# A change to a kernel

A Trainium2 kernel in raw Bass. Each change is traced through the code before it is run; then its result is given, and at the end why.

## The inputs

From the reference program:

~~~python
kernel_name = 'mk_perceiver_d1_seqx_r2_5db698'
~~~

The reference program's inputs, by name, type and shape:

~~~text
x: float32 [8, 128, 512]
ctx_1024: float32 [8, 2048, 512]
mask_BxS2_bk1: bool [8, 2048]
L0_xattn_Wq: float32 [512, 1024]
L0_xattn_Wkv: float32 [512, 2048]
L0_xattn_Wo: float32 [1024, 512]
L0_xattn_bo: float32 [512]
L0_attn_w_cq: float32 [512, 96]
L0_attn_g_qnorm: float32 [96]
L0_attn_w_dq_nope: float32 [96, 512]
L0_attn_w_dq_rope: float32 [96, 1024]
L0_attn_w_ckv: float32 [512, 32]
L0_attn_g_kvnorm: float32 [32]
L0_attn_w_dk_nope: float32 [32, 512]
L0_attn_w_dv: float32 [32, 512]
L0_attn_w_krope: float32 [512, 64]
L0_attn_w_imp: float32 [512, 1]
L0_attn_w_selk: float32 [512, 1536]
L0_attn_w_selv: float32 [512, 512]
L0_attn_w_wink: float32 [512, 1536]
L0_attn_w_winv: float32 [512, 512]
L0_attn_w_gate: float32 [512, 3]
L0_attn_w_proj: float32 [512, 512]
L0_ffn_Wq: float32 [512, 512]
L0_ffn_Wk_c: float32 [512, 128]
L0_ffn_Wv_c: float32 [512, 128]
L0_ffn_Wk: float32 [128, 512]
L0_ffn_Wv: float32 [128, 512]
L0_ffn_Wo: float32 [512, 512]
L0_ffn_W_shared_in: float32 [512, 2048]
L0_ffn_W_shared_out: float32 [1024, 512]
L0_ffn_W1_shared: float32 [512, 2048]
L0_ffn_W2_experts: float32 [8, 1024, 512]
L0_ffn_Wg_gate: float32 [512, 2]
L0_ffn_We_gate: float32 [512, 8]
L0_ffn_group_bias: float32 [2]
L0_ffn_expert_bias: float32 [8]
L0_ffn_norm1_w: float32 [512]
L0_ffn_norm2_w: float32 [512]
~~~

## The kernel

This version passes the check below. Parts that the changes do not touch are left out, as marked.

~~~python
from contextlib import ExitStack
import numpy as np
import concourse.bass as bass
from concourse import mybir
F32 = mybir.dt.float32
F32R = mybir.dt.float32r
I32 = mybir.dt.int32
U8 = mybir.dt.uint8
ALU = mybir.AluOpType
ACT = mybir.ActivationFunctionType
AX = mybir.AxisListType
P = 128
B = 8
D = 512
KC = D // P
TOK = B * P
M = 2048
H = 16
# ... lines 19 to 21 left out
BLK = 512
# ... lines 23 to 31 left out
NOPE, ROPE, VH = 32, 64, 32
QK = NOPE + ROPE
QL, KVL = 96, 32
NEG = -3.0e38
RMS_EPS = 1e-6
class Chain:
    def __init__(self, eng, sem, i, length):
        self.eng, self.sem, self.i, self.length, self.n = eng, sem, i, length, 0
    def link(self, ins):
        self.n += 1
        ins.then_inc(self.sem, 1)
        self.eng.wait_ge(self.sem, self.i * self.length + self.n)
    def end(self):
        assert self.n == self.length, self.n
def rsqrt_cols(v, c, y, x, tmp):
    c.link(v.tensor_scalar(tmp.bitcast(I32), x.bitcast(I32), 1, None, ALU.arith_shift_right))
    c.link(v.tensor_scalar(y.bitcast(I32), tmp.bitcast(I32), -1, RSQRT_GUESS, ALU.mult, ALU.add))
    for n in range(3):
        c.link(v.tensor_tensor(tmp, y, y, ALU.mult))
        c.link(v.tensor_tensor(tmp, tmp, x, ALU.mult))
        c.link(v.tensor_scalar(tmp, tmp, -0.5, 1.5, ALU.mult, ALU.add))
        c.link(v.tensor_tensor(y, y, tmp, ALU.mult))
def moments(v, c, out, x, stats, carry):
    c.link(v.bn_stats(stats, x))
    v.tensor_copy(carry, stats[:, 0:1])
    c.link(v.bn_aggr(out, stats))
# ... lines 58 to 64 left out
def flat(ap):
    return ap.rearrange("p k f -> p (k f)")
# ... lines 67 to 69 left out
        sb = lambda n, s, d=F32: ctx.enter_context(nc.sbuf_tensor("qa_" + n, s, d))
        sem = lambda n: ctx.enter_context(nc.semaphore("qa_" + n))
        QR = 3
        I = sb("ident", [P, P])
        WQ_hi = sb("wq_hi", [P, KC, INNER], F32R)
        WQ_lo = sb("wq_lo", [P, KC, INNER], F32R)
        X = sb("x", [P, B, D])
        XT_hi = sb("xt_hi", [P, KC, TOK], F32R)
        XT_lo = sb("xt_lo", [P, KC, TOK], F32R)
        stats = sb("stats", [P, 6])
        mom = sb("mom", [P, B, 2])
        rs = sb("rs", [P, 3, B])
# ... lines 82 to 87 left out
        vchain, normed, turned, xt_hi, xt_lo = sem("vchain"), sem("normed"), sem("turned"), sem("xt_hi_done"), sem("xt_lo_done")
        q_done, hi_done, lo_done, q_out = sem("q_done"), sem("hi_done"), sem("lo_done"), [sem(f"out{n}") for n in range(QR)]
        GROUPS = [(c, t) for t in range(2) for c in range(PAIRS)]
        NQ = len(GROUPS)
# ... lines 92 to 94 left out
        raw = lambda n: flat(RAW[:, n % 2])
# ... lines 96 to 173 left out
            def split(n):
                a.wait_ge(raw_in[n % 2], raw_value(n))
                for hi, _, src in parts_of(n):
                    last = a.copy(hi, src)
                last.then_inc(hi_split, 1)
# ... lines 179 to 221 left out
        sb = lambda n, s, d=F32: ctx.enter_context(nc.sbuf_tensor(n, s, d))
        sem = lambda n: ctx.enter_context(nc.semaphore(n))
# ... lines 224 to 264 left out
        AHEAD = [(K, 0), (K, 1), (V, 0), (V, 1)]
# ... lines 266 to 591 left out
G4 = 4
# ... lines 593 to 598 stand in the diff
        out.append((RAW[:, :, at:at + n], w.rearrange("(k p) n -> p k n", p=P)[:, :, bass.ds(g * n, n)]))
        at += n
    return out
# ... lines 602 to 617 stand in the diff
        OT_hi = sb("ot_hi", [P, 2, INNER], F32R)
# ... lines 619 to 629 stand in the diff
        def done(n):
            if n not in sems:
# ... lines 632 to 650 stand in the diff
                sp.dma_start(OT[:, b % 2], o_t[b].rearrange("c p t -> p c t")).then_inc(loaded[b % 2], 16)
            def load_x(b):
                sp.dma_start(X[:, b % 2, :], x[b]).then_inc(x_in[b % 2], 16)
            sp.dma_start(BO[:], bo.partition_broadcast(P)).then_inc(bo_in, 16)
# ... lines 655 to 662 stand in the diff
                sp.dma_start(dst, src).then_inc(const_in, 16)
# ... lines 664 to 675 left out
            sp.wait_ge(prefetched, 16 * len(prefetch))
            for par in range(2):
# ... lines 678 to 684 stand in the diff
                    g.wait_ge(ot_hi, b + 1)
                    if b == 1:
                        g.wait_ge(ot_lo, 1)
                    g.tensor_tensor(OT_lo[:, par], flat(OT[:, par]), OT_hi[:, par].bitcast(F32), ALU.subtract).then_inc(ot_lo, 1)
                if b == 0:
# ... lines 690 to 698 stand in the diff
                if b >= 2:
                    a.wait_ge(loaded[b % 2], 16 * (b // 2))
                    a.wait_ge(xo_done, b - 1)
                a.copy(OT_hi[:, b % 2], flat(OT[:, b % 2])).then_inc(ot_hi, 1)
            split(0)
            split(1)
            for k in STEPS:
                if k + 2 < B:
                    split(k + 2)
                if 0 <= k - 1 < B:
                    b = k - 1
                    a.wait_ge(x_turned, b + 1)
                    a.copy(XT_hi[:, :, b * P:(b + 1) * P], bank(2 + b % 2).rearrange("p (k f) -> p k f", k=KC)).then_inc(xt_hi, 1)
# ... lines 712 to 721 stand in the diff
            link = c.link
            v.wait_ge(ot_hi, 1)
            v.tensor_tensor(OT_lo[:, 0], flat(OT[:, 0]), OT_hi[:, 0].bitcast(F32), ALU.subtract).then_inc(ot_lo, 1)
            for k in STEPS:
# ... lines 726 to 737 left out
                if 0 <= k - 1 < B:
                    b = k - 1
                    v.wait_ge(xt_hi, b + 1)
                    s_ = slice(b * P, (b + 1) * P)
                    v.tensor_tensor(XT_lo[:, :, s_], bank(2 + b % 2).rearrange("p (k f) -> p k f", k=KC), XT_hi[:, :, s_].bitcast(F32),
                                    ALU.subtract).then_inc(xt_lo, 1)
# ... lines 744 to 782 stand in the diff
                if k < B:
# ... lines 784 to 793 left out
                if 0 <= k - 1 < B:
# ... lines 795 to 802 left out
                    mm.then_inc(x_turned, 1)
                if 0 <= k - 2 < B:
# ... lines 805 to 811 stand in the diff
                    for kk in range(KC):
                        for n, xt in enumerate((XT_lo, XT_hi)):
# ... lines 814 to 833 stand in the diff
        W_hi, W_lo = WA
        PW_hi, PW_lo = (flat(w[:])[:, 0:KC * D] for w in WA)
# ... lines 836 to 838 left out
        T4 = sb("t4", [P, B, 4, G4, QK])
# ... lines 840 to 847 stand in the diff
        ps = ctx.enter_context(nc.psum_tensor("a_ps", [P, 8 * 512], F32))
        bank = lambda n, w=512, rows=P: ps[0:rows, n * 512:n * 512 + w]
        sem = lambda n: ctx.enter_context(nc.semaphore("a_" + n))
# ... lines 851 to 857 stand in the diff
        s_done, s_read, s_maxed, s_shifted, s_expd, rec_done, s_scaled, pv_done, o_read = (sem(n) for n in
# ... lines 859 to 864 stand in the diff
        index = {u: n for n, u in enumerate(RING)}
# ... lines 866 to 884 left out
        def _(sp):
# ... lines 886 to 893 left out
            load_dq(0)
# ... lines 895 to 901 stand in the diff
                else:
                    load_w(g + 1)
                    sp.wait_ge(vv_done, B * (g + 1))
                    load_dq(g + 1)
# ... lines 906 to 911 stand in the diff
                each = lambda t: t.unsqueeze(2).broadcast_to([P, 12, P])
# ... lines 913 to 922 left out
        def _(a):
            def split(n):
                a.wait_ge(w_in, 64 * n)
                for c0, c1 in PARTS:
                    a.copy(W_hi[:, :, c0:c1], RAW[:, :, c0:c1]).then_inc(w_hi_done, 1)
            def copy_keys(g, b):
                a.wait_ge(ks_done, B * g + b + 1)
# ... lines 930 to 938 stand in the diff
                    for n, at in ((1, 0), (2, GV), (0, 3 * GV)):
                        a.copy(V3[:, b, n], heads(vb[:, at:at + GV], G4)).then_inc(vv_copied, 1)
# ... lines 941 to 958 left out
        def _(v):
            def split(n):
                for m, (c0, c1) in enumerate(PARTS):
                    v.wait_ge(w_hi_done, 3 * n - 3 + m + 1)
# ... lines 963 to 972 stand in the diff
# ... lines 973 to 975 left out
                    H_ = ROPE // 2
# ... lines 977 to 1008 left out
        def _(t):
# ... lines 1010 to 1016 left out
            def keys(g, b):
                if b >= 2:
                    t.wait_ge(ks_copied, B * g + b - 1)
                dense(bank(b % 2, GK), b, 0, GK).then_inc(ks_done, 1)
# ... lines 1021 to 1030 stand in the diff
                    if b >= 2:
                        t.wait_ge(q_copied, 2 * (B * g + b - 1))
# ... lines 1033 to 1040 stand in the diff
                t.wait_ge(roped, B * (g + 1))
# ... lines 1042 to 1093 left out
        sb = lambda n, s, d=F32: ctx.enter_context(nc.sbuf_tensor("p_" + n, s, d))
        I = sb("ident", [P, P])
        W_hi, W_lo = (flat(w[:])[:, 0:KC * D].rearrange("p (k f) -> p k f", k=KC) for w in WA)
# ... lines 1097 to 1099 left out
        X1 = sb("x1", [P, B, D])
        X2 = sb("x2", [P, 4, D])
        stats = sb("stats", [P, 6])
        mom = sb("mom", [P, B, 2])
        rs = sb("rs", [P, 3, 2])
        ps = ctx.enter_context(nc.psum_tensor("p_ps", [P, 8 * 512], F32))
        bank = lambda n: ps[:, n * 512:(n + 1) * 512]
        sem = lambda n: ctx.enter_context(nc.semaphore("p_" + n))
        ident_in, wc_in, wq_in, wc_hi_done, wc_lo_done, vchain = (sem(n) for n in ("ident_in", "wc_in", "wq_in", "wc_hi_done", "wc_lo_done", "vchain"))
        x1_in = [sem(f"x1_in{b}") for b in range(B)]
        x2_out = [sem(f"x2_out{n}") for n in range(4)]
        ot_hi, ot_lo, y_done, x2_done, normed, x_turned, xt_hi, xt_lo = (sem(n) for n in
            ("ot_hi_done", "ot_lo_done", "y_done", "x2_done", "normed", "x_turned", "xt_hi", "xt_lo"))
        block = ctx.enter_context(nc.Block())
        HB = B // 2
        STEPS = range(HB + 2)
# ... lines 1116 to 1178 left out
            def turn(n, b):
                for j in range(KC):
                    mm = t.transpose(bank(n)[:, j * P:(j + 1) * P], ROWS[:, b, j * P:(j + 1) * P], I[:])
                return mm
# ... lines 1183 to 1201 left out
META_W = 16
GROUPS_E, EPG = 2, 4
E_ALL = GROUPS_E * EPG
def rms_scale(v, c, y, out, weight, stats, col):
    moments(v, c, col[:, 0:2], y, stats, col[:, 5:6])
    c.link(v.scalar_tensor_tensor(out=col[:, 2:3], in0=col[:, 0:1], scalar=col[:, 0:1], in1=col[:, 1:2], op0=ALU.mult, op1=ALU.add))
# ... lines 1208 to 1214 stand in the diff
        sb = lambda n, s, d=F32: ctx.enter_context(nc.sbuf_tensor("g_" + n, s, d))
        HALF = 512
        NL = GROUPS_E + E_ALL
        I = sb("ident", [P, P])
        ROPE_T = sb("rope", [P, 2, P])
        BIAS = sb("bias", [P, NL])
        N1 = sb("n1", [P, D])
        WG = sb("wg", [P, KC, NL])
# ... lines 1223 to 1232 stand in the diff
        QT = sb("qt", [P, KC, TOK])
        KT_ = sb("kt", [P, KC, TOK])
        V = sb("v", [P, B, D])
        PT = sb("pt", [P, H, P])
        R = flat(PT[:]).rearrange("p (r s f) -> p r s f", r=2, s=2)
        S = (sb("s", [P, H, P])[:], RAW[:].rearrange("p k (h f) -> p (k h) f", f=P), CT[:].rearrange("p a (h f) -> p (a h) f", f=P))
        mx = sb("mx", [P, 2, H])
        sm = sb("sm", [P, 2, H])
# ... lines 1241 to 1247 stand in the diff
        bank = lambda n, w=512: ps[:, n * 512:n * 512 + w]
# ... lines 1249 to 1252 left out
        sems = {n: ctx.enter_context(nc.semaphore("g_" + n)) for n in names}
        (const_in, wkv_in, wo_in, wq_hi_done, wq_lo_done, swapped, k_swapped, vchain,
         c_done, ct_copied, two_done, multiplied, roped, v_done, v_copied,
         s_done, maxed, s_expd, p_turned, pt_copied, pv_done, scaled, ot_hi, ot_lo, y_done, y_read, xf_done, f_turned, xt_hi,
         xt_lo, logits_done, lt_copied, logits_turned, logits_read, wg_hi_done, wg_lo_done, halved, summed, rec_done, prefetched) = (sems[n] for n in names)
# ... lines 1258 to 1264 stand in the diff
        @block.sync
        def _(sp):
# ... lines 1267 to 1269 left out
            pieces = ((I[:], ident), (ROPE_T[:], rope_t),
# ... lines 1271 to 1303 left out
        def _(a):
# ... lines 1305 to 1313 left out
            for k in STEPS:
# ... lines 1315 to 1333 left out
                if at(k - 2):
                    b = k - 2
                    a.wait_ge(pv_done, b + 1)
# ... lines 1337 to 1346 stand in the diff
        @block.vector
        def _(v):
# ... lines 1349 to 1367 left out
            for k in STEPS:
# ... lines 1369 to 1373 left out
                if at(k - 1):
                    b = k - 1
                    v.wait_ge(halved, 2 * (b + 1))
# ... lines 1377 to 1386 stand in the diff
                if at(k - 3):
# ... lines 1388 to 1399 stand in the diff
            v.wait_ge(logits_read, 1)
        @block.tensor
        def _(t_):
# ... lines 1403 to 1432 left out
            def turn(out, src):
                for j in range(KC):
                    mm = t_.transpose(out[:, j * P:(j + 1) * P], src[:, j * P:(j + 1) * P], I[:])
                return mm
            def turn_weights(b, n):
# ... lines 1438 to 1445 stand in the diff
            for k in STEPS:
# ... lines 1447 to 1476 left out
                if at(k - 3):
# ... lines 1478 to 1480 left out
                    if b:
                        t_.wait_ge(y_read, b)
# ... lines 1483 to 1495 stand in the diff
                exact(bank(t)[0:NL], [((WG_hi[:, j], WG_lo[:, j]), (XT_hi[:, j, half(t)], XT_lo[:, j, half(t)])) for j in range(KC)]
# ... lines 1497 to 1501 left out
GP = 4
def hidden_piece(w, RAW, j, q):
# ... lines 1504 to 1510 stand in the diff
        sem = lambda n: ctx.enter_context(nc.semaphore("d_" + n))
        HK = HID // P
# ... lines 1513 to 1519 stand in the diff
        HB_hi, HB_lo = (flat(XT_lo[:])[:, n * HK * P:(n + 1) * HK * P].rearrange("p (k f) -> p k f", k=HK) for n in range(2))
# ... lines 1521 to 1528 left out
        ORDER = sb("order", [P, 2 * P + B + B + 1 + EPG * EPG])
        BEFORE, TOKEN, EDGE, I = (ORDER[:, a:b] for a, b in ((0, P), (P, P + B), (P + B, P + 2 * B + 1), (P + 2 * B + 1, 2 * P + 2 * B + 1)))
# ... lines 1531 to 1533 left out
        G = flat(HS[:])[:, 2 * EPG * EPG * B:][:, 0:30 * B].rearrange("p (n b) -> p n b", b=B)
# ... lines 1535 to 1538 left out
        SIDE = sb("side", [P, B + 1])
# ... lines 1540 to 1545 left out
        stats = sb("stats", [P, 6])
        mom = sb("mom", [P, B, 2])
        rs = sb("rs", [P, 4, B // 2])
        ps = ctx.enter_context(nc.psum_tensor("d_ps", [P, 8 * 512], F32))
        bank = lambda n: ps[:, n * 512:(n + 1) * 512]
        raw_in = [sem(f"raw_in{q}") for q in range(GP)]
        w_hi_done, w_lo_done = sem("w_hi_done"), sem("w_lo_done")
        a_done, b_done, silu_done, h_done, h_hi, h_lo = (sem(n) for n in ("a_done", "b_done", "silu_done", "h_done", "h_hi", "h_lo"))
        out_done, added, zeroed, ones_set, meta_set = (sem(n) for n in ("out_done", "added", "zeroed", "ones_set", "meta_set"))
        n2_in, order_in, vchain = sem("n2_in"), sem("order_in"), sem("vchain")
# ... lines 1556 to 1564 left out
        NS = B + 1
# ... lines 1566 to 1625 left out
            def split(G, r):
                for q in range(GP):
                    g.wait_ge(raw_in[q], raw_value(G))
                    region_free(g, G, q)
                    g.tensor_tensor(W_hi[:, r, q], RAW[:, q], ZERO[:].broadcast_to([P, PW]), ALU.add).then_inc(w_hi_done, 1)
                    g.wait_ge(w_hi_done, GP * G + q + 1)
                    g.tensor_tensor(W_lo[:, r, q], RAW[:, q], W_hi[:, r, q].bitcast(F32), ALU.subtract).then_inc(w_lo_done, 1)
# ... lines 1633 to 1841 left out
                def turn(i, first):
                    for q in range(GP):
                        t_.wait_ge(w_lo_done, GP * (G0 + i) + q + 1)
                        for t in range(TH):
                            n = n0 + 2 * GP * i + TH * q + t
                            if not first or TH * q + t >= 2:
                                t_.wait_ge(h_done, n - 1)
                            for s in range(2):
                                m = 0
                                for k in range(KC):
                                    at = slice((s * KC + k) * P, (s * KC + k + 1) * P)
                                    for w, x_ in ((W_lo, XT_hi), (W_hi, XT_lo), (W_hi, XT_hi)):
                                        mm = t_.matmul(bank(2 * t + s), w[:, A_, q, at], x_[:, k, t * 512:(t + 1) * 512],
                                                       start=m == 0, stop=m == 3 * KC - 1)
                                        m += 1
                                mm.then_inc((a_done, b_done)[s], 1)
                        if first and q == 0:
                            rank()
# ... lines 1860 to 1916 left out
def clear_semaphores(nc):
    nums = sorted(nc.released_uncleared_semaphores)
    with nc.Block() as block:
        @block.gpsimd
        def _(g):
            g.sem_clear(range(nums[0], nums[-1] + 1))
def program(nc, x, ctx_t, mask, ident, rope, causal, rope_t, order, wq, wkv, front, attend, w_proj, ffn, dense, norm2, out):
    scratch = lambda n, s: nc.dram_tensor(n, s, F32, kind="Internal").ap()
    q_hi = scratch("q_hi_scratch", (PAIRS, P, TOK))
    q_lo = scratch("q_lo_scratch", (PAIRS, P, TOK))
    o_t = scratch("o_t_scratch", (B, PAIRS, P, P))
    x1 = scratch("x1_scratch", (B, P, D))
    x2 = scratch("x2_scratch", (B, P, D))
    xs = scratch("x_sorted_scratch", (TOK, D))
    bs = scratch("base_sorted_scratch", (TOK, D))
# ... lines 1932 to 1945 stand in the diff
                stage_queries(nc, x, wq, wkv, ctx_t, ident, q_hi, q_lo, WKV, C, RAW)
                OT = late.enter_context(nc.sbuf_tensor("ot", [P, 2, PAIRS, P], F32, side="right"))
                stage_cross(nc, ctx_t, mask, q_hi, q_lo, o_t, WKV, C, RAW, front[0], OT)
            clear_semaphores(nc)
            ROWS = sb("rows", [P, B, D])
            META = sb("meta", [P, B, META_W])
# ... lines 1952 to 1975 stand in the diff
DENSE = ["L0_ffn_" + n for n in ("W_shared_in", "W_shared_out", "W1_shared", "W2_experts")]
def tables():
    angle = np.outer(np.arange(P), 10000.0 ** (-np.arange(0, ROPE, 2) / ROPE))
    cos, sin = np.cos(angle), np.sin(angle)
    rope = np.stack([np.concatenate([cos, cos], 1), np.concatenate([sin, -sin], 1)], 1)
# ... lines 1981 to 1983 left out
    rope_t = np.stack([pairs(cos, cos), pairs(-sin, sin)], 1)
    causal = np.zeros((P, 3, P))
    causal[:, 0] = causal[:, 2] = np.triu(np.full((P, P), NEG), 1)
    f = lambda a: np.ascontiguousarray(a, np.float32)
    order = np.concatenate([np.triu(np.ones((P, P)), 1), np.arange(TOK).reshape(B, P).T,
                            np.tile(np.arange(B + 1) * P, (P, 1)), np.eye(P), np.tile(np.tril(np.ones((EPG, EPG)), -1).reshape(1, -1), (P, 1))], 1)
# ... lines 1990 to 1994 left out
    ctx = np.asarray(inputs["ctx_1024"]).reshape(B * M // BLK, BLK, KC, P)
# ... lines 1996 to 2010 left out
~~~

## The check

Each version is built for the chip and then run in the instruction-level simulator with its race detector on. The run must end, and the outputs must be finite and agree with the reference within bounds. A version can fail by a data race, a semaphore race, a deadlock, NaN or inf, wrong values, a read of memory that it has not written, or a refusal by the build. The simulator fills memory that was never written with NaN and refuses most reads of bytes that still belong to an earlier tile.

## Change 1, to the kernel above

~~~diff
--- before.py
+++ after.py
@@ -593,6 +593,8 @@
 NR = H // G4
 GK, GV = G4 * QK, G4 * VH
 NW = 2 * GK + 2 * GV
+NS = QL + KVL + ROPE + 3
+PARTS = ((0, GK), (GK, 2 * GK), (2 * GK, NW))
 def round_weights(wts, RAW, g):
     at, out = 0, []
     for w, n in zip(wts, (GK, GK, GV, GV)):
@@ -602,16 +604,12 @@
 def stage_front(nc, x, o_t, x1_d, wts, tables, keep, ROWS, prefetch, WA, RAW, OT):
     _, bo, w_cq, g_q, w_ckv, g_kv, w_kr, w_gate = wts
     WO_hi, WO_lo = (flat(w[:]).rearrange("p (k f) -> p k f", f=D) for w in WA)
-    ident, rope = tables
-    XT_hi, XT_lo, NQT, CKT, KRT, GATE = keep
+    ident = tables
+    XT_hi, XT_lo, S3, GQ, MEAN = keep
     with ExitStack() as ctx:
         sb = lambda n, s, d=F32: ctx.enter_context(nc.sbuf_tensor("t_" + n, s, d))
         I = sb("ident", [P, P])
-        ROPE_T = sb("rope", [P, 2, ROPE])
-        MEAN = sb("mean", [P, P])
         BO = sb("bo", [P, D])
-        GQ = sb("gq", [P, QL + KVL])
-        NS = QL + KVL + ROPE + 3
         WS = sb("ws", [P, KC, NS])
         X = sb("x", [P, 2, D])
         X1, XN = ROWS[:, 0:2], ROWS[:, 2:4]
@@ -619,11 +617,6 @@
         OT_lo = sb("ot_lo", [P, 2, INNER], F32R)
         stats = sb("stats", [P, 6])
         col = sb("col", [P, 8])
-        S3 = sb("s3", [P, B, NS])
-        ms = sb("ms", [P, 3, 2 * B])
-        NQ = sb("nq", [P, B, QL + KVL])
-        KR = sb("kr", [P, 2, B, ROPE])
-        gs = sb("gs", [P, 3, B, 3])
         ps = ctx.enter_context(nc.psum_tensor("t_ps", [P, 8 * 512], F32))
         bank = lambda n, w=512, rows=P: ps[0:rows, n * 512:n * 512 + w]
         sems = {}
@@ -632,19 +625,16 @@
                 sems[n] = ctx.enter_context(nc.semaphore("t_" + n))
             return sems[n]
         names = '''const_in round_hi round_lo vchain setup x_biased ot_hi ot_lo
-            xo_done x1_done x_normed x_turned xt_hi xt_lo s3_done s3_copied nq_done nq_turned ck_turned nqt_copied
-            gate_done gate_shifted gate_expd kr_done'''.split()
+            xo_done x1_done x_normed x_turned xt_hi xt_lo s3_done s3_copied'''.split()
         (const_in, round_hi, round_lo, vchain, setup, x_biased, ot_hi, ot_lo,
-         xo_done, x1_done, x_normed, x_turned, xt_hi, xt_lo, s3_done, s3_copied, nq_done, nq_turned, ck_turned, nqt_copied,
-         gate_done, gate_shifted, gate_expd, kr_done) = (done(n) for n in names)
+         xo_done, x1_done, x_normed, x_turned, xt_hi, xt_lo, s3_done, s3_copied) = (done(n) for n in names)
         loaded, x_in = [done("loaded0"), done("loaded1")], [done("x_in0"), done("x_in1")]
         ident_in, bo_in, prefetched = done("ident_in"), done("bo_in"), done("prefetched")
         x1_out = [done("x1_out0"), done("x1_out1")]
         block = ctx.enter_context(nc.Block())
         rows = lambda w: w.rearrange("(k p) n -> p k n", p=P)
-        NC = 7
+        NC = 6
         STEPS = range(B + 2)
-        half = lambda w, n: flat(w[:, 2 * n:2 * n + 2])
         @block.sync
         def _(sp):
             def load_parts(b):
@@ -655,8 +645,7 @@
             load_x(0)
             sp.dma_start(I[:], ident).then_inc(ident_in, 16)
             load_x(1)
-            pieces = ((ROPE_T[:], rope),
-                      (GQ[:, 0:QL], g_q.partition_broadcast(P)), (GQ[:, QL:], g_kv.partition_broadcast(P)),
+            pieces = ((GQ[:, 0:QL], g_q.partition_broadcast(P)), (GQ[:, QL:], g_kv.partition_broadcast(P)),
                       (WS[:, :, 0:QL], rows(w_cq)), (WS[:, :, QL:QL + KVL], rows(w_ckv)),
                       (WS[:, :, QL + KVL:NS - 3], rows(w_kr)), (WS[:, :, NS - 3:NS], rows(w_gate)))
             for dst, src in pieces:
@@ -678,7 +667,7 @@
                 sp.wait_ge(x1_out[par], 16 * B // 2)
         @block.gpsimd
         def _(g):
-            g.memset(MEAN[:], 1.0 / P).then_inc(setup, 1)
+            g.memset(MEAN, 1.0 / P).then_inc(setup, 1)
             for b in range(B):
                 par = b % 2
                 if b:
@@ -690,9 +679,6 @@
                     g.wait_ge(bo_in, 16)
                 g.wait_ge(x_in[par], 16 * (b // 2 + 1))
                 g.tensor_tensor(X[:, par, :], X[:, par, :], BO[:], ALU.add).then_inc(x_biased, 1)
-            for n in range(2):
-                g.wait_ge(round_hi, n + 1)
-                g.tensor_tensor(half(WA[1], n), half(RAW, n), half(WA[0], n).bitcast(F32), ALU.subtract).then_inc(round_lo, 1)
         @block.scalar
         def _(a):
             def split(b):
@@ -712,10 +698,8 @@
                 if k == B - 1:
                     a.wait_ge(prefetched, 16 * len(prefetch))
                     a.wait_ge(xo_done, B)
-                    for n in range(2):
-                        a.copy(half(WA[0], n), half(RAW, n)).then_inc(round_hi, 1)
-            a.wait_ge(gate_shifted, 1)
-            a.activation(gs[:, 1], gs[:, 0], ACT.Exp).then_inc(gate_expd, 1)
+                    for c0, c1 in PARTS:
+                        a.copy(WA[0][:, :, c0:c1], RAW[:, :, c0:c1]).then_inc(round_hi, 1)
         @block.vector
         def _(v):
             c = Chain(v, vchain, 0, 0)
@@ -744,39 +728,12 @@
                 if 0 <= k - 2 < B:
                     v.wait_ge(s3_done, k - 1)
                     v.tensor_copy(S3[:, k - 2], bank(4 + k % 2, NS)).then_inc(s3_copied, 1)
-            v.wait_ge(const_in, 16 * NC)
+                if k - B + 1 in range(2):
+                    n = k - B + 1
+                    c0, c1 = PARTS[n]
+                    v.wait_ge(round_hi, n + 1)
+                    v.tensor_tensor(WA[1][:, :, c0:c1], RAW[:, :, c0:c1], WA[0][:, :, c0:c1].bitcast(F32), ALU.subtract).then_inc(round_lo, 1)
             v.wait_ge(s3_copied, B)
-            ranks = S3[:, :, 0:QL + KVL]
-            link(v.tensor_tensor(NQ[:], ranks, ranks, ALU.mult))
-            for r, s_ in enumerate((slice(0, QL), slice(QL, QL + KVL))):
-                sums = ms[:, 0, r * B:(r + 1) * B]
-                link(v.tensor_reduce(sums, NQ[:, :, s_], AX.X, ALU.add))
-                link(v.tensor_scalar(sums, sums, 1.0 / (s_.stop - s_.start), RMS_EPS, ALU.mult, ALU.add))
-            rsqrt_cols(v, c, ms[:, 1], ms[:, 0], ms[:, 2])
-            for r, s_ in enumerate((slice(0, QL), slice(QL, QL + KVL))):
-                w = s_.stop - s_.start
-                link(v.tensor_tensor(NQ[:, :, s_], S3[:, :, s_], ms[:, 1, r * B:(r + 1) * B].unsqueeze(2).broadcast_to([P, B, w]), ALU.mult))
-                v.tensor_tensor(NQ[:, :, s_], NQ[:, :, s_], GQ[:, s_].unsqueeze(1).broadcast_to([P, B, w]), ALU.mult).then_inc(nq_done, 1)
-            v.wait_ge(gate_done, 1)
-            link(v.tensor_reduce(ms[:, 0, 0:B], bank(6, 3 * B).rearrange("p (b g) -> p b g", b=B), AX.X, ALU.max))
-            v.tensor_tensor(gs[:, 0], bank(6, 3 * B).rearrange("p (b g) -> p b g", b=B), ms[:, 0, 0:B].unsqueeze(2).broadcast_to([P, B, 3]),
-                            ALU.subtract).then_inc(gate_shifted, 1)
-            kr = S3[:, :, QL + KVL:NS - 3]
-            R = ROPE // 2
-            link(v.tensor_scalar(kr, kr, 1.0 / H, None, ALU.mult))
-            link(v.tensor_tensor(KR[:, 0], kr, ROPE_T[:, 0:1, :].broadcast_to([P, B, ROPE]), ALU.mult))
-            link(v.tensor_tensor(KR[:, 1], kr, ROPE_T[:, 1:2, :].broadcast_to([P, B, ROPE]), ALU.mult))
-            v.tensor_tensor(KRT[:, :, 0:R], KR[:, 0, :, 0:R], KR[:, 1, :, R:], ALU.add).then_inc(kr_done, 1)
-            v.tensor_tensor(KRT[:, :, R:], KR[:, 0, :, R:], KR[:, 1, :, 0:R], ALU.add).then_inc(kr_done, 1)
-            v.wait_ge(gate_expd, 1)
-            link(v.tensor_reduce(ms[:, 0, B:2 * B], gs[:, 1], AX.X, ALU.add))
-            link(v.reciprocal(ms[:, 0, B:2 * B], ms[:, 0, B:2 * B]))
-            v.tensor_tensor(GATE[:], gs[:, 1], ms[:, 0, B:2 * B].unsqueeze(2).broadcast_to([P, B, 3]), ALU.mult)
-            for n in range(2):
-                v.wait_ge((nq_turned, ck_turned)[n], 1)
-                dst, w = ((NQT, QL), (CKT, KVL))[n]
-                v.tensor_copy(dst[:], ps[0:w, 2 * n * 512:(2 + 2 * n) * 512]).then_inc(nqt_copied, 1)
-            v.wait_ge(nqt_copied, 2)
         @block.tensor
         def _(t):
             for k in STEPS:
@@ -805,7 +762,6 @@
                     b = k - 2
                     if b == 0:
                         t.wait_ge(const_in, 16 * NC)
-                        t.wait_ge(setup, 1)
                     t.wait_ge(xt_lo, b + 1)
                     if b >= 2:
                         t.wait_ge(s3_copied, b - 1)
@@ -814,20 +770,18 @@
                             mm = t.matmul(bank(4 + b % 2, NS), xt[:, kk, b * P:(b + 1) * P].bitcast(F32), WS[:, kk, :],
                                           start=kk == 0 and n == 0, stop=kk == KC - 1 and n == 1)
                     mm.then_inc(s3_done, 1)
-            t.wait_ge(s3_copied, B)
-            t.matmul(bank(6, 3 * B), MEAN[:], S3[:, :, NS - 3:NS], start=True, stop=True).then_inc(gate_done, 1)
-            for n, (o, s_, w) in enumerate(((0, slice(0, QL), QL), (2, slice(QL, QL + KVL), KVL))):
-                t.wait_ge(nq_done, n + 1)
-                for b in range(B):
-                    mm = t.transpose(ps[0:w, o * 512 + b * P:o * 512 + (b + 1) * P], NQ[:, b, s_], I[:])
-                mm.then_inc((nq_turned, ck_turned)[n], 1)
-def stage_attend(nc, wts, tables, keep, O2, RAW, WA, w_proj, PROJ_RAW):
+def stage_attend(nc, wts, tables, keep, S, O2, RAW, WA, w_proj, PROJ_RAW):
     w_dqn, w_dqr, w_dkn, w_dv, w_selk, w_selv, w_wink, w_winv = wts
     ident, rope, causal = tables
-    XT_hi, XT_lo, NQT, CKT, KRT, GATE = keep
+    XT_hi, XT_lo, S3, GQ, MEAN = keep
     with ExitStack() as ctx:
         sb = lambda n, s, d=F32: ctx.enter_context(nc.sbuf_tensor("a_" + n, s, d))
-        PARTS = ((0, GK), (GK, 2 * GK), (2 * GK, NW))
+        RANKS = sb("ranks", [QL + KVL, TOK])
+        NQT, CKT = RANKS[0:QL, :], RANKS[QL:, :]
+        KRT = sb("krt", [P, B, ROPE])
+        GATE = sb("gate", [P, B, 3])
+        ms = sb("ms", [P, 3, 2 * B])
+        gs = sb("gs", [P, 2, B, 3])
         I = sb("ident", [P, P])
         ROPE_T = sb("rope", [P, 2, ROPE])
         CAUSAL = sb("causal", [P, 3, P])
@@ -840,8 +794,9 @@
         V3 = sb("v3", [P, B, 3, G4, VH])
         QT = sb("qt", [QK, 2, G4, P])
         K3T = sb("k3t", [QK, 2, G4, 3, P])
-        S = sb("s", [P, 3, 12, P])
         PT = sb("pt", [P, 12, P])
+        NQ = flat(S[:, 0])[:, 0:B * (QL + KVL)].rearrange("p (b f) -> p b f", b=B)
+        KR = S[:].rearrange("p n m f -> p (n m f)")[:, TOK:2 * TOK].rearrange("p (n b f) -> p n b f", n=2, b=B)
         R = flat(PT[:]).rearrange("p (a n d) -> p a n d", a=2, n=12)
         mx = sb("mx", [P, 2, 12])
         rec = sb("rec", [P, 2, 12])
@@ -851,7 +806,9 @@
         const_in, w_in, dq_in, w_hi_done, w_lo_done, kr_set = (sem(n) for n in
             ("const_in", "w_in", "dq_in", "w_hi_done", "w_lo_done", "kr_set"))
         pw_in, pw_hi, pw_lo = sem("pw_in"), sem("pw_hi_done"), sem("pw_lo_done")
-        vchain = sem("vchain")
+        vchain, hchain = sem("vchain"), sem("hchain")
+        nq_done, nq_turned, ck_turned, nqt_copied, gate_done, gate_shifted, gate_expd, kr_done, gate_set, first_lo = (sem(n) for n in
+            ("nq_done", "nq_turned", "ck_turned", "nqt_copied", "gate_done", "gate_shifted", "gate_expd", "kr_done", "gate_set", "first_lo"))
         ks_done, kw_done, vv_done, q_done = sem("ks_done"), sem("kw_done"), sem("vv_done"), sem("q_done")
         ks_copied, kw_copied, vv_copied, q_copied, roped = sem("ks_copied"), sem("kw_copied"), sem("vv_copied"), sem("q_copied"), sem("roped")
         ring_done, ring_copied = sem("ring_done"), sem("ring_copied")
@@ -859,6 +816,7 @@
             ("s_done", "s_read", "s_maxed", "s_shifted", "s_expd", "rec_done", "s_scaled", "pv_done", "o_read"))
         block = ctx.enter_context(nc.Block())
         LAGB = 3
+        AHEAD = 4
         STEPS = range(B + LAGB)
         RING = [u for k in STEPS for u in ([("turn", k, T) for T in range(4)] if k < B else []) +
                 ([("p", k - LAGB, n) for n in range(3)] if k >= LAGB else [])]
@@ -895,7 +853,9 @@
             for dst, src in ((I[:], ident), (ROPE_T[:], rope), (CAUSAL[:], causal)):
                 sp.dma_start(dst, src).then_inc(const_in, 16)
             def body(g, first, last):
-                if not first:
+                if first:
+                    sp.wait_ge(first_lo, 1)
+                else:
                     sp.wait_ge(w_lo_done, 3 * g)
                 if last:
                     sp.dma_start(PROJ_RAW.rearrange("p (k n) -> p k n", k=KC), w_proj.rearrange("(k p) n -> p k n", p=P)).then_inc(pw_in, 16)
@@ -906,6 +866,7 @@
             rounds(sp, body)
         @block.gpsimd
         def _(g_):
+            g_.wait_ge(kr_done, 2)
             for b in range(B):
                 g_.tensor_copy(T4[:, b, K1_, :, NOPE:], KRT[:, b:b + 1, :].broadcast_to([P, G4, ROPE])).then_inc(kr_set, 1)
             def body(g, first, last):
@@ -930,9 +891,24 @@
                 a.copy(T4[:, b, KS_].rearrange("p h d -> p (h d)"), bank(b % 2, GK)).then_inc(ks_copied, 1)
                 a.wait_ge(kw_done, B * g + b + 1)
                 a.copy(T4[:, b, KW_].rearrange("p h d -> p (h d)"), bank(2 + b % 2, GK)).then_inc(kw_copied, 1)
+            def gate_exp():
+                a.wait_ge(gate_shifted, 1)
+                a.activation(gs[:, 1], gs[:, 0], ACT.Exp).then_inc(gate_expd, 1)
+            def copy_ranks():
+                for n, (dst, w, turned) in enumerate(((NQT, QL, nq_turned), (CKT, KVL, ck_turned))):
+                    a.wait_ge(turned, 1)
+                    a.copy(dst, ps[0:w, (6 - 2 * n) * 512:(8 - 2 * n) * 512]).then_inc(nqt_copied, 1)
             def body(g, first, last):
+                if first:
+                    for b in range(AHEAD):
+                        copy_keys(g, b)
+                    copy_ranks()
                 for b in range(B):
-                    if first or b >= LAGB:
+                    if first and b == 1:
+                        gate_exp()
+                    if first and b + AHEAD < B:
+                        copy_keys(g, b + AHEAD)
+                    if not first and b >= LAGB:
                         copy_keys(g, b)
                     a.wait_ge(vv_done, B * g + b + 1)
                     vb = bank(4 + b % 2)
@@ -963,10 +939,49 @@
                     v.tensor_tensor(W_lo[:, :, c0:c1], RAW[:, :, c0:c1], W_hi[:, :, c0:c1].bitcast(F32), ALU.subtract
                                     ).then_inc(w_lo_done, 1)
             v.wait_ge(const_in, 48)
+            h = Chain(v, hchain, 0, 0)
+            def normalise_ranks():
+                ranks = S3[:, :, 0:QL + KVL]
+                h.link(v.tensor_tensor(NQ, ranks, ranks, ALU.mult))
+                for r, s_ in enumerate((slice(0, QL), slice(QL, QL + KVL))):
+                    sums = ms[:, 0, r * B:(r + 1) * B]
+                    h.link(v.tensor_reduce(sums, NQ[:, :, s_], AX.X, ALU.add))
+                    h.link(v.tensor_scalar(sums, sums, 1.0 / (s_.stop - s_.start), RMS_EPS, ALU.mult, ALU.add))
+                rsqrt_cols(v, h, ms[:, 1], ms[:, 0], ms[:, 2])
+                for r, s_ in enumerate((slice(0, QL), slice(QL, QL + KVL))):
+                    w = s_.stop - s_.start
+                    h.link(v.tensor_tensor(NQ[:, :, s_], S3[:, :, s_], ms[:, 1, r * B:(r + 1) * B].unsqueeze(2).broadcast_to([P, B, w]), ALU.mult))
+                    v.tensor_tensor(NQ[:, :, s_], NQ[:, :, s_], GQ[:, s_].unsqueeze(1).broadcast_to([P, B, w]), ALU.mult).then_inc(nq_done, 1)
+            def shared_keys_and_gates():
+                v.wait_ge(gate_done, 1)
+                means = bank(4, 3 * B).rearrange("p (b g) -> p b g", b=B)
+                h.link(v.tensor_reduce(ms[:, 0, 0:B], means, AX.X, ALU.max))
+                v.tensor_tensor(gs[:, 0], means, ms[:, 0, 0:B].unsqueeze(2).broadcast_to([P, B, 3]), ALU.subtract).then_inc(gate_shifted, 1)
+            def rope_shared():
+                kr = S3[:, :, QL + KVL:NS - 3]
+                H_ = ROPE // 2
+                h.link(v.tensor_scalar(kr, kr, 1.0 / H, None, ALU.mult))
+                h.link(v.tensor_tensor(KR[:, 0], kr, ROPE_T[:, 0:1, :].broadcast_to([P, B, ROPE]), ALU.mult))
+                h.link(v.tensor_tensor(KR[:, 1], kr, ROPE_T[:, 1:2, :].broadcast_to([P, B, ROPE]), ALU.mult))
+                v.tensor_tensor(KRT[:, :, 0:H_], KR[:, 0, :, 0:H_], KR[:, 1, :, H_:], ALU.add).then_inc(kr_done, 1)
+                v.tensor_tensor(KRT[:, :, H_:], KR[:, 0, :, H_:], KR[:, 1, :, 0:H_], ALU.add).then_inc(kr_done, 1)
+            def gates():
+                v.wait_ge(gate_expd, 1)
+                h.link(v.tensor_reduce(ms[:, 0, B:2 * B], gs[:, 1], AX.X, ALU.add))
+                h.link(v.reciprocal(ms[:, 0, B:2 * B], ms[:, 0, B:2 * B]))
+                v.tensor_tensor(GATE[:], gs[:, 1], ms[:, 0, B:2 * B].unsqueeze(2).broadcast_to([P, B, 3]), ALU.mult).then_inc(gate_set, 1)
+                v.wait_ge(gate_set, 1)
+            shared_keys_and_gates()
+            normalise_ranks()
+            c0, c1 = PARTS[2]
+            v.tensor_tensor(W_lo[:, :, c0:c1], RAW[:, :, c0:c1], W_hi[:, :, c0:c1].bitcast(F32), ALU.subtract).then_inc(first_lo, 1)
+            rope_shared()
             def body(g, first, last):
                 c = Chain(v, vchain, g, 3 * B)
                 link = c.link
                 for b in range(B):
+                    if first and b == 4:
+                        gates()
                     v.wait_ge(q_done, B * g + b + 1)
                     v.tensor_copy(T4[:, b, Q_, :, 0:NOPE], heads(bank(6 + b % 2, GV), G4)).then_inc(q_copied, 1)
                     v.tensor_copy(T4[:, b, Q_, :, NOPE:], heads(bank(6 + b % 2, GK)[:, GV:], G4)).then_inc(q_copied, 1)
@@ -1021,10 +1036,29 @@
                 if b >= 2:
                     t.wait_ge(kw_copied, B * g + b - 1)
                 dense(bank(2 + b % 2, GK), b, GK, 2 * GK).then_inc(kw_done, 1)
+            def means():
+                t.matmul(bank(4, 3 * B), MEAN, S3[:, :, NS - 3:NS], start=True, stop=True).then_inc(gate_done, 1)
+            def turn_ranks():
+                t.wait_ge(const_in, 48)
+                for n, (o, s_, w) in enumerate(((6, slice(0, QL), QL), (4, slice(QL, QL + KVL), KVL))):
+                    t.wait_ge(nq_done, n + 1)
+                    if n == 1:
+                        t.wait_ge(gate_shifted, 1)
+                    for b in range(B):
+                        mm = t.transpose(ps[0:w, o * 512 + b * P:o * 512 + (b + 1) * P], NQ[:, b, s_], I[:])
+                    mm.then_inc((nq_turned, ck_turned)[n], 1)
+                t.wait_ge(nqt_copied, 2)
             def body(g, first, last):
+                if first:
+                    means()
+                    for b in range(AHEAD):
+                        keys(g, b)
+                    turn_ranks()
                 for b in range(B):
                     tok = slice(b * P, (b + 1) * P)
-                    if first or b >= LAGB:
+                    if first and b + AHEAD < B:
+                        keys(g, b + AHEAD)
+                    if not first and b >= LAGB:
                         keys(g, b)
                     if b == 0:
                         t.wait_ge(dq_in, 64 * (g + 1))
@@ -1033,8 +1067,11 @@
                     t.matmul(bank(6 + b % 2, GK), NQT[:, tok], DQ[:], start=True, stop=True).then_inc(q_done, 1)
                     if b >= 2:
                         t.wait_ge(vv_copied, 4 * (B * g + b - 1))
-                    if b == 0 and not first:
-                        t.wait_ge(w_lo_done, 3 * g)
+                    if b == 0:
+                        if first:
+                            t.wait_ge(first_lo, 1)
+                        else:
+                            t.wait_ge(w_lo_done, 3 * g)
                     dense(bank(4 + b % 2, 2 * GV), b, 2 * GK, NW)
                     t.matmul(bank(4 + b % 2)[:, 2 * GV:], CKT[:, tok], DK[:], start=True, stop=True).then_inc(vv_done, 1)
                 t.wait_ge(vv_copied, 4 * B * (g + 1))
@@ -1208,7 +1245,7 @@
     c.link(v.tensor_scalar(col[:, 2:3], col[:, 2:3], RMS_EPS, None, ALU.add))
     rsqrt_cols(v, c, col[:, 3:4], col[:, 2:3], col[:, 4:5])
     return v.scalar_tensor_tensor(out=out, in0=y, scalar=col[:, 3:4], in1=weight, op0=ALU.mult, op1=ALU.mult)
-def stage_ffn_attend(nc, wts, tables, ROWS, XT_hi, XT_lo, LG, prefetch, WC, RAW):
+def stage_ffn_attend(nc, wts, tables, ROWS, XT_hi, XT_lo, LG, prefetch, WC, RAW, W4):
     _, _, _, wk, wv, wo, wg, we, g_bias, e_bias, norm1 = wts
     ident, rope_t = tables
     with ExitStack() as ctx:
@@ -1223,10 +1260,7 @@
         WG_hi = sb("wg_hi", [P, KC, NL], F32R)
         WG_lo = sb("wg_lo", [P, KC, NL], F32R)
         WC_raw, WC_hi, WC_lo = WC
-        WQ_hi = sb("wq_hi", [P, KC, D], F32R)
-        WQ_lo = sb("wq_lo", [P, KC, D], F32R)
-        WS_hi = sb("ws_hi", [P, KC, D], F32R)
-        WS_lo = sb("ws_lo", [P, KC, D], F32R)
+        WQ_hi, WQ_lo, WS_hi, WS_lo = W4
         WK = sb("wk", [P, 2, D])
         WV = sb("wv", [P, D])
         CT = sb("ct", [P, 2, TOK])
@@ -1241,7 +1275,8 @@
         OT_hi = sb("ot_hi", [P, D], F32R)
         OT_lo = sb("ot_lo", [P, D], F32R)
         stats = sb("stats", [P, 6])
-        col = sb("col", [P, 8])
+        mom = sb("mom", [P, B, 2])
+        rs = sb("rs", [P, 4, 4])
         LT = sb("lt", [NL, TOK])
         SS = flat(WC_raw[:]).rearrange("p (h f) -> p h f", h=H)
         ps = ctx.enter_context(nc.psum_tensor("g_ps", [P, 8 * 512], F32))
@@ -1258,7 +1293,9 @@
         block = ctx.enter_context(nc.Block())
         UNITS = [(w, c, t) for w in ("q", "k") for c in range(KC) for t in range(2)]
         NU = len(UNITS)
-        STEPS = range(B + 5)
+        STEPS = range(B + 4)
+        NORMS = {B: range(0, 4), B + 1: range(4, 6), B + 2: range(6, 8)}
+        TURNS = {k + 1: bs for k, bs in NORMS.items()}
         at = lambda k: 0 <= k < B
         VALUES = {0: range(0, 4), 1: range(4, 8)}
         NC = 7
@@ -1337,10 +1374,9 @@
                     if b:
                         a.wait_ge(y_done, b)
                     a.copy(OT_hi[:], bank(6)).then_inc(ot_hi, 1)
-                if at(k - 5):
-                    b = k - 5
+                for b in TURNS.get(k, ()):
                     a.wait_ge(f_turned, b + 1)
-                    a.copy(XT_hi[:, :, b * P:(b + 1) * P], bank(5).rearrange("p (k f) -> p k f", k=KC)).then_inc(xt_hi, 1)
+                    a.copy(XT_hi[:, :, b * P:(b + 1) * P], bank(b % 4).rearrange("p (k f) -> p k f", k=KC)).then_inc(xt_hi, 1)
             for t in range(2):
                 a.wait_ge(logits_done, t + 1)
                 a.copy(LT[:, t * HALF:(t + 1) * HALF], bank(t)[0:NL]).then_inc(lt_copied, 1)
@@ -1377,10 +1413,6 @@
                     v.tensor_reduce(sm[:, b % 2], SS[:, :, 0:P // 4], AX.X, ALU.add).then_inc(summed, 1)
                     v.wait_ge(summed, b + 1)
                     v.reciprocal(sm[:, b % 2], sm[:, b % 2]).then_inc(rec_done, 1)
-                if at(k - 4):
-                    b = k - 4
-                    v.wait_ge(y_read, b + 1)
-                    rms_scale(v, c, ROWS[:, b], ROWS[:, b], N1[:], stats[:], col[:]).then_inc(xf_done, 1)
                 if at(k - 2):
                     v.wait_ge(ot_hi, k - 1)
                     v.tensor_tensor(OT_lo[:], bank(6), OT_hi[:].bitcast(F32), ALU.subtract).then_inc(ot_lo, 1)
@@ -1388,12 +1420,23 @@
                     b = k - 3
                     v.wait_ge(y_done, b + 1)
                     v.tensor_tensor(ROWS[:, b], bank(7), ROWS[:, b], ALU.add).then_inc(y_read, 1)
-                if at(k - 5):
-                    b = k - 5
+                    v.wait_ge(y_read, b + 1)
+                    moments(v, c, mom[:, b], ROWS[:, b], stats[:], rs[:, 3, 0:1])
+                for b in TURNS.get(k, ()):
                     s_ = slice(b * P, (b + 1) * P)
                     v.wait_ge(xt_hi, b + 1)
-                    v.tensor_tensor(XT_lo[:, :, s_], bank(5).rearrange("p (k f) -> p k f", k=KC), XT_hi[:, :, s_].bitcast(F32),
+                    v.tensor_tensor(XT_lo[:, :, s_], bank(b % 4).rearrange("p (k f) -> p k f", k=KC), XT_hi[:, :, s_].bitcast(F32),
                                     ALU.subtract).then_inc(xt_lo, 1)
+                if k in NORMS:
+                    bs = NORMS[k]
+                    s_, w = slice(bs.start, bs.stop), len(bs)
+                    link(v.tensor_tensor(rs[:, 0, 0:w], mom[:, s_, 0], mom[:, s_, 0], ALU.mult))
+                    link(v.tensor_tensor(rs[:, 0, 0:w], rs[:, 0, 0:w], mom[:, s_, 1], ALU.add))
+                    link(v.tensor_scalar(rs[:, 0, 0:w], rs[:, 0, 0:w], RMS_EPS, None, ALU.add))
+                    rsqrt_cols(v, c, rs[:, 1, 0:w], rs[:, 0, 0:w], rs[:, 2, 0:w])
+                    for n, b in enumerate(bs):
+                        v.scalar_tensor_tensor(out=ROWS[:, b], in0=ROWS[:, b], scalar=rs[:, 1, n:n + 1], in1=N1[:], op0=ALU.mult, op1=ALU.mult
+                                               ).then_inc(xf_done, 1)
             v.wait_ge(logits_turned, 1)
             v.tensor_tensor(LG[:], bank(2, NL * B).rearrange("p (b n) -> p n b", b=B), BIAS[:].unsqueeze(2).broadcast_to([P, NL, B]),
                             ALU.add).then_inc(logits_read, 1)
@@ -1438,8 +1481,6 @@
                 if n == 0:
                     t_.wait_ge(scaled, b + 1)
                     t_.wait_ge(v_copied, B)
-                    if b >= 4:
-                        t_.wait_ge(xt_lo, b - 3)
                 if 4 * b + n >= 2:
                     t_.wait_ge(pt_copied, 4 * b + n - 1)
                 turn(bank(5 - n % 2), flat(S[b % 3][:, 4 * n:4 * n + 4])).then_inc(p_turned, 1)
@@ -1483,13 +1524,13 @@
                     t_.wait_ge(ot_lo, b + 1)
                     exact(bank(7), [((OT_hi[:, j * P:(j + 1) * P], OT_lo[:, j * P:(j + 1) * P]), (WQ_hi[:, j], WQ_lo[:, j]))
                                     for j in range(KC)]).then_inc(y_done, 1)
-                if at(k - 5):
-                    b = k - 5
-                    t_.wait_ge(pt_copied, 4 * min(b + 4, B) - 1)
+                for b in TURNS.get(k, ()):
                     t_.wait_ge(xf_done, b + 1)
-                    if b:
-                        t_.wait_ge(xt_lo, b)
-                    turn(bank(5), ROWS[:, b]).then_inc(f_turned, 1)
+                    if b == 0:
+                        t_.wait_ge(s_expd, H * B)
+                    if b >= 4:
+                        t_.wait_ge(xt_lo, b - 3)
+                    turn(bank(b % 4), ROWS[:, b]).then_inc(f_turned, 1)
             t_.wait_ge(xt_lo, B)
             t_.wait_ge(wg_lo_done, 1)
             for t in range(2):
@@ -1504,7 +1545,7 @@
     dst = RAW[:, q].rearrange("p (s k f) -> p s k f", s=2, k=KC)
     rows = w.rearrange("(k p) n -> p k n", p=P)
     return [(dst[:, s], rows[:, :, s * HID + j * P:s * HID + (j + 1) * P]) for s in range(2)]
-def stage_dense(nc, x2_d, xs_d, bs_d, ms_d, wts, order, norm2, ROWS, XT_hi, XT_lo, META, LG, RAW, out):
+def stage_dense(nc, x2_d, xs_d, bs_d, ms_d, wts, order, norm2, ROWS, XT_hi, XT_lo, META, LG, RAW, W_hi, out):
     w_in, w_out, w1, w2 = wts
     with ExitStack() as ctx:
         sb = lambda n, s, d=F32: ctx.enter_context(nc.sbuf_tensor("d_" + n, s, d))
@@ -1513,7 +1554,6 @@
         PW = 2 * D
         TH = TOK // 512
         EH = D // 2
-        W_hi = sb("w_hi", [P, 2, GP, PW], F32R)
         W_lo = sb("w_lo", [P, 2, GP, PW], F32R)
         HT_hi = sb("ht_hi", [P, HK, TOK], F32R)
         HT_lo = sb("ht_lo", [P, HK, TOK], F32R)
@@ -1932,14 +1972,14 @@
     ms = scratch("meta_sorted_scratch", (TOK, META_W))
     with ExitStack() as ctx:
         sb = lambda n, s, d=F32: ctx.enter_context(nc.sbuf_tensor(n, s, d))
+        WA_ = sb("wa", [P, 2, KC, TOK], F32R)
+        WA = WA_[:, 0], WA_[:, 1]
         XT_hi = sb("xt_hi", [P, KC, TOK], F32R)
         XT_lo = sb("xt_lo", [P, KC, TOK], F32R)
-        with ExitStack() as early, ExitStack() as late:
-            far = lambda n, s, d=F32: early.enter_context(nc.sbuf_tensor(n, s, d, side="right"))
-            WA = far("wa_hi", [P, KC, TOK], F32R), far("wa_lo", [P, KC, TOK], F32R)
-            RAW = far("raw", [P, 2, KC, BLK])
-            ROUND_RAW = RAW[:].rearrange("p n k f -> p (n k f)").rearrange("p (k f) -> p k f", k=KC)
-            WKV = WA, (XT_hi, XT_lo)
+        RAW = sb("raw", [P, 2, KC, BLK])
+        ROUND_RAW = RAW[:].rearrange("p n k f -> p (n k f)").rearrange("p (k f) -> p k f", k=KC)
+        WKV = WA, (XT_hi, XT_lo)
+        with ExitStack() as late:
             with ExitStack() as inner:
                 sb_in = lambda n, s, d=F32: inner.enter_context(nc.sbuf_tensor(n, s, d))
                 C = sb_in("c_hi", [P, 2, KC, BLK], F32R), sb_in("c_lo", [P, 2, KC, BLK], F32R)
@@ -1952,24 +1992,27 @@
             LG = sb("lg", [P, GROUPS_E + E_ALL, B])
             with ExitStack() as inner:
                 sb_in = lambda n, s, d=F32: inner.enter_context(nc.sbuf_tensor(n, s, d))
-                RANKS = sb_in("ranks", [QL + KVL, TOK])
-                keep = (XT_hi, XT_lo, RANKS[0:QL, :], RANKS[QL:, :], sb_in("krt", [P, B, ROPE]), sb_in("gate", [P, B, 3]))
+                S = sb_in("s", [P, 3, 12, P])
+                spare = S[:].rearrange("p n m f -> p (n m f)")
+                S3 = spare[:, 3 * 12 * P - B * NS:].rearrange("p (b f) -> p b f", b=B)
+                keep = (XT_hi, XT_lo, S3, spare[:, 2 * TOK:2 * TOK + P], spare[:, 2 * TOK + P:2 * TOK + 2 * P])
                 w_selk, w_selv, w_wink, w_winv = attend[4:]
                 first_round = round_weights((w_selk, w_wink, w_selv, w_winv), ROUND_RAW, 0)
-                stage_front(nc, x, o_t, x1, front, (ident, rope), keep, ROWS, first_round, WA, ROUND_RAW, OT)
+                stage_front(nc, x, o_t, x1, front, ident, keep, ROWS, first_round, WA, ROUND_RAW, OT)
                 late.close()
-                stage_attend(nc, attend, (ident, rope, causal), keep, ROWS, ROUND_RAW, WA, w_proj, flat(ROUND_RAW)[:, 0:KC * D])
-            middle = ctx.enter_context(ExitStack())
+                stage_attend(nc, attend, (ident, rope, causal), keep, S, ROWS, ROUND_RAW, WA, w_proj, flat(ROUND_RAW)[:, 0:KC * D])
+        with ExitStack() as middle:
             sb_in = lambda n, s, d=F32: middle.enter_context(nc.sbuf_tensor(n, s, d))
             WC = sb_in("wc_raw", [P, KC, 2 * DC]), sb_in("wc_hi", [P, KC, 2 * DC], F32R), sb_in("wc_lo", [P, KC, 2 * DC], F32R)
             WQ_raw = sb_in("wq_raw", [P, KC, D])
             stage_project(nc, x1, x2, ident, ROWS, XT_hi, XT_lo, WA, ffn[1:3], WC, ffn[0], WQ_raw)
-        clear_semaphores(nc)
-        DENSE_RAW = ctx.enter_context(nc.sbuf_tensor("dense_raw", [P, GP, 2 * D], F32, side="right"))
-        first_pieces = [piece for q in range(GP) for piece in hidden_piece(dense[0], DENSE_RAW, q, q)]
-        stage_ffn_attend(nc, ffn, (ident, rope_t), ROWS, XT_hi, XT_lo, LG, first_pieces, WC, WQ_raw)
-        middle.close()
-        stage_dense(nc, x2, xs, bs, ms, dense, order, norm2, ROWS, XT_hi, XT_lo, META, LG, DENSE_RAW, out)
+            clear_semaphores(nc)
+            DENSE_RAW = RAW[:].rearrange("p n k f -> p (n k f)").rearrange("p (q f) -> p q f", q=GP)
+            first_pieces = [piece for q in range(GP) for piece in hidden_piece(dense[0], DENSE_RAW, q, q)]
+            W4 = [WA_[:, n // 2].rearrange("p k f -> p (k f)")[:, n % 2 * KC * D:(n % 2 + 1) * KC * D].rearrange("p (k f) -> p k f", k=KC) for n in range(4)]
+            stage_ffn_attend(nc, ffn, (ident, rope_t), ROWS, XT_hi, XT_lo, LG, first_pieces, WC, WQ_raw, W4)
+        W_hi = WA_[:].rearrange("p n k f -> p (n k f)").rearrange("p (r q f) -> p r q f", r=2, q=GP)
+        stage_dense(nc, x2, xs, bs, ms, dense, order, norm2, ROWS, XT_hi, XT_lo, META, LG, DENSE_RAW, W_hi, out)
 FRONT = ["L0_xattn_Wo", "L0_xattn_bo"] + ["L0_attn_" + n for n in ("w_cq", "g_qnorm", "w_ckv", "g_kvnorm", "w_krope", "w_gate")]
 ATTEND = ["L0_attn_" + n for n in ("w_dq_nope", "w_dq_rope", "w_dk_nope", "w_dv", "w_selk", "w_selv", "w_wink", "w_winv")]
 FFN = ["L0_ffn_" + n for n in ("Wq", "Wk_c", "Wv_c", "Wk", "Wv", "Wo", "Wg_gate", "We_gate", "group_bias", "expert_bias", "norm1_w")]
~~~

### Trace

1. Hunks in order.
 - Module level: `NS` = 96+32+64+3 = 195 and `PARTS` = (0,384),(384,768),(768,1024).
 - `stage_front`: loses rank normalisation, gates and shared-key RoPE. `NC` goes 7 to 6. The low-half rounding moves from GpSimd to VectorE, parts 0 and 1 only.
 - `stage_attend`: takes `S` from outside and gains `RANKS`, `KRT`, `GATE`, `ms`, `gs`, views `NQ` and `KR`, eleven semaphores, `AHEAD = 4`, and banks 4 to 7 for means and rank transposes.
 - `stage_ffn_attend`: norms are batched (`NORMS`, `TURNS`), feature transposes go to `bank(b % 4)`, and WQ/WS become `W4`.
 - `stage_dense`: takes `W_hi`.
 - `program`: `WA_` and `RAW` become permanent; `S` carries `S3`, `GQ`, `MEAN`.

2. Overlay in `S` (3·12·128 = 4608 floats). `NQ` is 0–1024, `KR` 1024–2048, `GQ` 2048–2176, `MEAN` 2176–2304, and `S3` 4608−1560 = 3048 to 4608. All are disjoint. `NQ` lies within `S[:, 0]` (1536 floats). Shapes agree: `KR` gives f = 1024/16 = 64 = ROPE.

3. Front: writers of the moved buffers. `MEAN` is memset by GpSimd; its `t.wait_ge(setup, 1)` went, but its reader moved to the next Block. `GQ` arrives by two of the six `pieces` (2 + 4 = 6 = `NC`), and the tensor queue still waits `const_in, 16 * NC`. `S3` is closed by `v.wait_ge(s3_copied, B)`. The old code likewise handed `KRT` over the Block end, with no printed wait on `kr_done`.

4. Front rounding. ScalarE at k=7 waits `prefetched` and `xo_done, B`, then gives three `round_hi`. VectorE at k=7 waits `round_hi` 1, at k=8 waits 2. Can VectorE at k=7 block what ScalarE needs? Its own k=7 work stands earlier in the step, and `xo_done` 8 rests on `ot_lo` from GpSimd. No cycle shows. Writing `WA[1]` over Wo_lo is ordered through `xo_done` then `round_hi`.

5. Attend, first round, tensor queue. `means()` writes bank 4. `keys(0..3)` use banks 0–3; b=2 waits `ks_copied` 1, b=3 waits 2. ScalarE starts with `copy_keys` 0..3, so these flow. Keys need only columns 0 to 768 of `W_lo`, both rounded in the front.

6. Rank transposes. `NQT` fills banks 6–7 (8·128 columns, 96 rows) after `nq_done` 1. `CKT` fills banks 4–5 after `nq_done` 2 and `gate_shifted`, so VectorE has finished reading the means in bank 4. ScalarE's slices are `(6-2n)*512:(8-2n)*512`: banks 6–7, then 4–5, matching. The copy to `RANKS[QL:]` starts at partition 96 with 32 rows. `t.wait_ge(nqt_copied, 2)` guards both reuse of banks 4–7 and the reads of `NQT` and `CKT`.

7. VectorE preamble. `gate_done`, then `gate_shifted`; normalise gives `nq_done` 1 and 2; then part 2 of `W_lo` gives `first_lo`; then `rope_shared`. The unlinked subtraction reads `ms[:, 0, 0:B]`, and normalise later rewrites those bytes as `sums`. Is that write-after-read open? A linked multiply stands between and its completion is waited for. The Trainium skill's PSUM page calls VectorE's queue strict FIFO, so the older read is past. Each read-after-write in the chain has an `h.link`.

8. RAW reuse. SyncE waits `first_lo` before `load_w(1)`, and parts 0 and 1 were read inside the front Block. The tensor queue waits `first_lo` before the first `dense(..., 2 * GK, NW)`.

9. Deadlock trial. At b=0 the tensor queue issues keys(4), needing `ks_copied` 3, already given. ScalarE copies key 4, then waits `vv_done` 1. At b=1 ScalarE runs `gate_exp` (`gate_shifted` long set). VectorE waits `gate_expd` at b=4. Query 4 needs `q_copied` 6, given by VectorE at b=2. At b=3 both engines handle key 7; from b=4 neither handles any. Counts reach 8.

10. Life of the overlay. Scores overwrite `S` only after the tensor queue's `roped, B` wait, which follows VectorE's preamble and the tensor queue's own reads of `NQ`, `S3`, `MEAN`. GpSimd waits `kr_done, 2` before reading `KRT`. `GATE` is written at b=4 and waited for by VectorE through `gate_set`. Its users are left out.

11. Space in attend, bytes per partition. Outer: 32768 (WA) + 32768 (XT) + 16384 + 16384 + 512 + 320 = 99136. Inner: S 18432, RANKS 4096, KRT 2048, GATE 96, ms and gs 384, ident/rope/causal 2560, T4 49152, V3 12288, QT 4096, K3T 12288, PT 6144, mx and rec 192. Inner sum 111776, total 210912. `DQ` and `DK` are on left-out lines; one shared 384-column tensor would add 1536, giving 212448 against about 208 KiB. The old total was 384 less, so the growth is small; a full sum cannot be formed.

12. Space in ffn. WA (32768) and RAW (16384) replace the four WQ/WS tensors and `DENSE_RAW`, byte for byte. Growth is 64 + 64 − 32 = 96 bytes. If `DC` is 128, the printed tensors add to about 212192 bytes, below the limit. In dense, `W_hi` is 2·4·1024 floats = all 8192 of `WA_`.

13. ffn steps run k=0..11. Row b's residual lands at k=b+3, with moments behind `y_read, b + 1`. `NORMS`: k=8 needs rows 0–3 (0–5 ready), k=9 needs 4–5 (6 ready), k=10 needs 6–7 (7 ready). The formula mean² + var + eps matches `rms_scale`. `link` in this stage is defined, if at all, on left-out lines; so is any length check of `c`.

14. Transposes. At k=9 the tensor queue waits `xf_done` 1..4, all from VectorE at k=8. Row 4 at k=10 reuses bank 0 after `xt_lo` 1, and VectorE's `xt_lo` follows `xt_hi`, so both readers have left. VectorE at k=9 writes XT_lo 0–3 before norms 4–5; the tensor queue needs those norms only at k=10. No cycle.

15. Banks 0–3 at row 0. The guard is `s_expd, H * B` = 128. Would it be reached? The increment is left out; with one exponential per head and row it is. Bank 5 no longer takes features, so dropping the `xt_lo` wait in `turn_weights` leaves only bank 4/5 reuse under `pt_copied`.

16. Stack order. `late.close()` frees right-side `OT` after the front. `middle` now closes by `with`, after ffn and before dense, as before. `W4` is first used after project's Block has ended.

17. Weighing. No fault follows from the printed lines. The riskiest new access is the `CKT` transpose into bank 4 while the gate means live there; `t.wait_ge(gate_shifted, 1)` closes it. Residual doubt lies in unseen definitions (`link`, the `s_expd` count) and tight space. The forecast is a pass.

Verdict before the run: it passes the check (chance of passing: 76 in 100).

### Result

The version passed the check. It also gave the right result on a Trainium2 chip.

## Why change 1 passed

A near version failed with a data race:

~~~text
RaceCondition: Single-core race (core 0)
READ(raw) without proper synchronization with prior op WRITE(raw) that updates a_w_in to 48, but this READ only waited on a_w_in >= 0. The prior op is SDMA packets on HWDGE queue of SP (qSPDynamicHW) engines 0,1,2,3,4,5,6,7,8,9,10,11,12,13,14,15 (#261 on engine 0).
Prior Instruction I-20090 :  SP DMACopy out=[dt.float32@raw_set+768:[[4096, 128], [1024, 4], [1, 128]]] in=[dt.float32@in_L0_attn_w_selv_set+128:[[512, 128], [65536, 4], [1, 128]]] queue=qSPDynamicHW mode=Copy oob_is_err=True cce_op=AluOpType.bypass single_packet=False ant_dge_precooked=True  update:S[a_w_in]+=16
[cut]
~~~

From that version to this one:

~~~diff
--- before.py
+++ after.py
@@ -854,5 +854,7 @@
                 sp.dma_start(dst, src).then_inc(const_in, 16)
             def body(g, first, last):
-                if not first:
+                if first:
+                    sp.wait_ge(first_lo, 1)
+                else:
                     sp.wait_ge(w_lo_done, 3 * g)
                 if last:
~~~

The easiest place to break was `RAW` in the attend stage. Before the change GpSimd rounded the whole low half inside `stage_front`, so all reads of the first round's `RAW` stood in that earlier Block, and SyncE could call `load_w(1)` in the first round with no wait. The change leaves `PARTS[2]`, columns 768 to 1024, to VectorE inside `stage_attend`: `v.tensor_tensor(W_lo[:, :, c0:c1], RAW[:, :, c0:c1], ...).then_inc(first_lo, 1)`. SyncE now needs `if first: sp.wait_ge(first_lo, 1)` ahead of that load.

The near version differs only by that branch. Its message names a DMA write at `raw_set+768`, 128 columns per k, from `w_selv` at offset 128, which is round 1, bringing `a_w_in` to 48, the third of four pieces. The reader's line is cut; it is likely this subtraction, since it reads `RAW` from column 768 with no wait on `w_in`, which fits `a_w_in >= 0`.

The deciding rule is on the Trainium skill's architecture page: engines run in parallel and synchronise only through semaphores. `first_lo` is raised by the reading instruction itself, so the load starts after the read. The version with the wait passed the simulator and gave the right result on the chip; the near version on a chip: not run.

The trace in hindsight. Step 8 decided it: it pairs SyncE's `first_lo` wait before `load_w(1)` with the `RAW` read of the third part, exactly the order the near version lacked. Step 17 names the `CKT` transpose into bank 4 as riskiest; that access is closed by `gate_shifted`, but the run that failed did so on `RAW`.

The result settles that the build found room, that `link` exists in the ffn stage, and that `s_expd` reaches the awaited 128. Those points in steps 11, 12, 13 and 15 rested on left-out lines or on an assumed `DC`. Recounting gives the same 210912 bytes in attend before the unseen tensors and 212192 in ffn for `DC` 128.

To carry over. When part of a staging buffer's reading moves from an earlier Block into the one that refills it, check that the first refill waits on the moved read, even if the first trip needed no wait before.
